# A change to a kernel

A Trainium2 kernel in raw Bass for eight cores. Each change is traced through the code before it is run; then its result is given, and at the end why.

## The inputs

From the reference program:

~~~python
kernel_name = 'mk_conv_seq_d1_conv_nhwc64_785c9d'
~~~

The reference program's inputs, by name, type and shape, before any split over the cores:

~~~text
x: float32 [2, 256, 64, 64]
L0_conv_spiral_eye: float32 [4096, 4096]
L0_conv_despiral_eye: float32 [4096, 4096]
L0_conv_despiral_r_eye: float32 [4096, 4096]
L0_conv_ln_gamma: float32 [256]
L0_conv_ln_beta: float32 [256]
L0_conv_m1_in_proj: float32 [256, 1024]
L0_conv_m1_conv_w: float32 [512, 4]
L0_conv_m1_conv_b: float32 [512]
L0_conv_m1_x_proj: float32 [512, 48]
L0_conv_m1_dt_w: float32 [16, 512]
L0_conv_m1_dt_b: float32 [512]
L0_conv_m1_A_log: float32 [512, 16]
L0_conv_m1_D: float32 [512]
L0_conv_m1_out_proj: float32 [512, 256]
L0_conv_m2_in_proj: float32 [256, 1024]
L0_conv_m2_conv_w: float32 [512, 4]
L0_conv_m2_conv_b: float32 [512]
L0_conv_m2_x_proj: float32 [512, 48]
L0_conv_m2_dt_w: float32 [16, 512]
L0_conv_m2_dt_b: float32 [512]
L0_conv_m2_A_log: float32 [512, 16]
L0_conv_m2_D: float32 [512]
L0_conv_m2_out_proj: float32 [512, 256]
L0_conv_conv_w: float32 [256, 512]
L0_conv_conv_b: float32 [256]
~~~

## The kernel

This version passes the check below. Parts that the changes do not touch are left out, as marked.

~~~python
from contextlib import ExitStack
import concourse.bass as bass
from concourse import mybir
F32 = mybir.dt.float32
BF16 = mybir.dt.bfloat16
I32 = mybir.dt.int32
ALU = mybir.AluOpType
ACT = mybir.ActivationFunctionType
CORES = 8
P = 128
BATCH, DIM, L = 2, 256, 4096
DIRS = 2
SHARES = CORES // BATCH
LO = L // SHARES
DIN, DS, DTR, TAPS = 512, 16, 16, 4
T = 512
NCH = L // T
KD = DIM // P
KI = DIN // P
NT = L // P
NTO = LO // P
NEYE = NT + DIRS * NTO
UNITS = DIRS * NCH
TC = T // P
PAD = TAPS - 1
EPS = 1e-5
SP_CLIP = 40.0
W = 2 * DS
LAG = 2
RING = 5
HALVES = 2
KH = KI // HALVES
PAIRS = DS // 2
STEPS_PER_UNIT = HALVES * PAIRS
BLOCKS = 4
B_RING, C_RING = 2, 3
X_RING = 4
PIECES = 4
PIECE = NT // PIECES
FIND_RING, COUNT_RING = PIECES, 2
EARLY_TILES = 8
EARLY_RING = 16
C_LAG = 2
GATE_AFTER = 7
SILU_AFTER = 5
FLAG_UNIT = UNITS - 1
STEPS = {0: [("x0", 1), ("x1", 1)], 1: [("x2", 1), ("x3", 1)], 2: [("c0", 1)], 3: [("c1", 1)],
         4: [("c2", 1), ("t2", -1), ("t3", -1)], 5: [("c3", 1), ("z0", 0)], 6: [("z1", 0), ("z2", 0)], 7: [("proj", 1)],
         8: [("d0", 1), ("d1", 1)], 10: [("z3", 0)], 11: [("o0", -1)], 12: [("o1", -1)], 13: [("d2", 1), ("d3", 1)],
         15: [("t0", 0), ("t1", 0)]}
MAKE = (2, 0, 9, 0)
LATE_MAKE = (0, 0, 9, 0)
GRAB = (0, 1, 0, 9)
SOFT_AT = {(8, 0): (0, 0), (8, 1): (0, 1), (8, 2): (1, 0), (8, 3): (1, 1), (9, 0): (2, 0), (9, 1): (2, 1),
           (13, 0): (0, 2), (13, 1): (0, 3), (13, 2): (1, 2), (13, 3): (1, 3), (14, 0): (2, 2), (14, 1): (2, 3)}
STEP_SIZES = {9: (0, 1), 14: (2, 3)}
SUMS_AT = {(9, 2): (0, 0, 0), (9, 3): (0, 0, 1), (1, 2): (-1, 1, 0), (1, 3): (-1, 1, 1)}
POOL_TWO = (1, 5, 9, 13)
GATHER_UNITS = 6
def vector_blocks(g):
    n, s = divmod(g, STEPS_PER_UNIT)
    return BLOCKS - 2 if n >= GATHER_UNITS and s in POOL_TWO else BLOCKS - 1
def find_steps():
    at = {EARLY_TILES: 1, EARLY_TILES + 1: 3, EARLY_TILES + 2: 5, EARLY_TILES + 3: 7}
    for i in range(EARLY_TILES + 4, NT):
        n, slot = divmod(i - EARLY_TILES - 2, 4)
        at[i] = n * STEPS_PER_UNIT + (3, 7, 11, 15)[slot]
    for i in range(NT, NEYE):
        n, half = divmod(i - NT, 2)
        at[i] = (n + GATHER_UNITS) * STEPS_PER_UNIT + (7, 15)[half]
    return at
FIND_AT = find_steps()
GATHER_LATER, MOMENTS_LATER, NORM_LATER = 2, 3, 4
TURN_AT = {i: (i // TC - 2) * STEPS_PER_UNIT + (12, 12, 15, 15)[i % TC] for i in range(EARLY_TILES, NT)}
COUNT_STEPS = [n * STEPS_PER_UNIT + s for n in range(UNITS) for s in range(STEPS_PER_UNIT)
               if n >= GATHER_UNITS or s % 2 == 0][:NEYE * PIECES]
COUNT_AT = {g: p for p, g in enumerate(COUNT_STEPS)}
FIND_RELOAD, COUNT_RELOAD = 3, 4
def slot_of(p):
    return p % EARLY_RING if p < PIECES * EARLY_TILES else p % FIND_RING
def before(p):
    return max((o for o in range(p) if slot_of(o) == slot_of(p)), default=None)
def turns(p):
    return sum(slot_of(o) == slot_of(p) for o in range(p + 1))
def block_products(kind, n):
    return [(kind + str(j), n) for j in range(KI)]
TAIL = [("t2", UNITS - 1), ("t3", UNITS - 1), ("o0", UNITS - 1), ("o1", UNITS - 1)]
class Plan:
    def __init__(self, again):
        self.again = again
        first = (block_products("x", 0) + block_products("c", 0) + [("proj", 0)] + block_products("d", 0))
        if not again:
            first = ([("f", 0), ("f", 1), ("f", 2), ("n", 0), ("f", 3), ("n", 1), ("n", 2), ("n", 3)]
                     + block_products("x", 0) + [("f", 4), ("c0", 0), ("c1", 0), ("f", 5), ("c2", 0), ("c3", 0), ("n", 4),
                                                 ("proj", 0), ("n", 5), ("f", 6)] + block_products("d", 0)
                     + [("f", 7), ("n", 6), ("n", 7)])
        self.first = first
        self.products = first + [p for n in range(UNITS) for s in range(STEPS_PER_UNIT) for p in self.step(n, s)] + TAIL
        self.index = {p: i for i, p in enumerate(self.products)}
    def step(self, n, s):
        g = n * STEPS_PER_UNIT + s
        mine = []
        if not self.again:
            mine += [("f", i) for i, at in FIND_AT.items() if at == g and s in (7, 15)]
        mine += [(kind, n + later) for kind, later in STEPS.get(s, []) if 0 <= n + later < UNITS]
        if not self.again:
            mine += [("f", i) for i, at in FIND_AT.items() if at == g and s not in (7, 15)]
            mine += [("n", i) for i, at in TURN_AT.items() if at == g]
            if n == 0 and s in (11, 12):
                mine += [("w" + str(k), s - 11) for k in range(KI)]
            if n == FLAG_UNIT and s == 6:
                mine.append(("flag", 0))
        return mine
class Carve:
    def __init__(self, arena):
        self.arena, self.at = arena, 0
    def take(self, n):
        a = self.arena[:, self.at:self.at + n]
        self.at += n
        assert self.at <= self.arena.shape[1], (self.at, self.arena.shape)
        return a
class Layout:
    def __init__(self, arena):
# ... lines 124 to 143 left out
        self.x_in_words = c.take(2 * KD * T)
        self.x_in = [self.x_in_words[:, b * KD * T:(b + 1) * KD * T].rearrange("p (k n) -> p k n", k=KD) for b in range(2)]
        self.x_pre = c.take(KI * (T + PAD)).rearrange("p (k n) -> p k n", k=KI)
        self.xs = [c.take(KI * T).rearrange("p (k n) -> p k n", k=KI) for _ in range(2)]
        self.zs = [c.take(KI * T).rearrange("p (k n) -> p k n", k=KI) for _ in range(2)]
        self.y_tok = c.take(TC * KH * P).rearrange("p (q n) -> p q n", q=TC)
        self.delta = [c.take(KI * T).rearrange("p (k n) -> p k n", k=KI) for _ in range(2)]
        self.u = c.take(KI * T).rearrange("p (k n) -> p k n", k=KI)
        self.b_bc = [c.take(2 * T) for _ in range(B_RING)]
        self.c_bc = [c.take(2 * T) for _ in range(C_RING)]
        self.proj = c.take(T)
        self.state = [c.take(DS * KI).rearrange("p (s k) -> p s k", s=DS) for _ in range(DIRS)]
        late = c.take(TC * DIM + KI * T)
        self.res = late[:, 0:TC * DIM].rearrange("p (q n) -> p q n", q=TC)
        self.yg = late[:, TC * DIM:].rearrange("p (k n) -> p k n", k=KI)
# ... lines 159 to 182 left out
    def __init__(self, lay, sem, name):
        self.lay = lay
        self.x_ld, self.z_ld, self.proj_ld = sem(name + "w_x_ld"), sem(name + "w_z_ld"), sem(name + "w_proj_ld")
    def load_x(self, queue, t, d):
        queue.dma_start(self.lay.w_in[:, :, 0:DIN], t["in_proj"][d][:, :, 0:DIN]).then_inc(self.x_ld, 16)
    def load_z(self, queue, t, d):
        queue.dma_start(self.lay.w_in[:, :, DIN:], t["in_proj"][d][:, :, DIN:]).then_inc(self.z_ld, 16)
    def load_projections(self, queue, t, d):
        lay = self.lay
        queue.dma_start(lay.w_proj[:, :, 0:W], t["x_proj"][d][:, :, DTR:]).then_inc(self.proj_ld, 16)
        queue.dma_start(lay.w_proj[:, :, W:], t["x_proj"][d][:, :, 0:DTR]).then_inc(self.proj_ld, 16)
        queue.dma_start(lay.w_dt[W:W + DTR], t["dt_w"][d]).then_inc(self.proj_ld, 16)
def build(nc, t):
    with ExitStack() as ctx:
        def sem(name):
            return ctx.enter_context(nc.semaphore(name))
        def psum(name, shape):
            return ctx.enter_context(nc.psum_tensor(name, shape, F32))
        y_ps = psum("y_ps", [P, 2, T])
        da_ps = psum("da_ps", [P, BLOCKS, T])
        g_ps = psum("g_ps", [P, 2, T])
        words = 54 * 1024 - 512 + 300
        arena = ctx.enter_context(nc.sbuf_tensor("arena", [P, words], F32))
        xt_scr = nc.dram_tensor("xt_scr", (NCH, P, KD * T), F32).ap()
        tok_scr = nc.dram_tensor("tok_scr", (DIRS * L, DIM), F32).ap()
        bc_scr = nc.dram_tensor("bc_scr", (UNITS, W, T), F32).ap()
        rows = ctx.enter_context(nc.sbuf_tensor("rows", [P, NEYE], I32))
        perm = ctx.enter_context(nc.sbuf_tensor("perm", [1, 2], I32))
        lay = Layout(arena)
# ... lines 212 to 216 left out
def dense_prologue(nc, t, arena, lay, y_ps, g_ps, xt_scr, perm, sem):
# ... lines 218 to 230 left out
    with nc.Block() as block:
# ... lines 232 to 249 left out
            def normed_transposes(i):
                pe.wait_ge(xn_done, i + 1)
                if i:
                    pe.wait_ge(tr_used, KD * i)
                for h in range(KD):
                    m = nc.tensor.transpose(g_ps[:, 0, h * P:(h + 1) * P], xn[:, i % 2, h * P:(h + 1) * P], ident)
                m.then_inc(tr_done, 1)
# ... lines 257 to 286 left out
        def _(act):
            def take_transposes(i):
                ch, q = divmod(i, TC)
                act.wait_ge(tr_done, i + 1)
                if q == 0 and ch:
                    act.wait_ge(xt_out, 16 * ch)
                for h in range(KD):
                    nc.scalar.activation(xtf[:, h, q * P:(q + 1) * P], g_ps[:, 0, h * P:(h + 1) * P], ACT.Identity,
                                         bias=gb[:, KD + h:KD + h + 1], scale=gb[:, h:h + 1]).then_inc(tr_used, 1)
            gathered = act.value_load(perm[0:1, 0:1], min_val=0, max_val=1)
            with act.If(gathered == 0):
                nc.scalar.preload_act_table_set("natural_log_exp_and_others")
                for i in range(NT):
# ... lines 300 to 302 left out
                    nc.scalar.activation(rstd[:, i % 2:i % 2 + 1], lnv[:, i % 2:i % 2 + 1], ACT.Exp,
                                         scale=-0.5).then_inc(rstd_done, 1)
                    if i:
                        take_transposes(i - 1)
                take_transposes(NT - 1)
def scan_phase(nc, t, lay, y_ps, da_ps, g_ps, xt_scr, tok_scr, bc_scr, rows, perm, got_ld, all_sems, again):
    name = "again_" if again else ""
    def sem(of):
        return all_sems(name + of)
    def once(of):
        return None if again else all_sems(of)
    plan = Plan(again)
    index = plan.index
    ident, hb, x_in, x_pre, xs, zs = lay.ident, lay.hb, lay.x_in, lay.x_pre, lay.xs, lay.zs
    delta, u, y_tok, yg, res, proj, state = lay.delta, lay.u, lay.y_tok, lay.yg, lay.res, lay.proj, lay.state
    b_bc, c_bc, a_neg = lay.b_bc, lay.c_bc, lay.a_neg
    conv_w = [a[:, 0:KI * TAPS].rearrange("p (k a) -> p k a", k=KI) for a in lay.small]
    conv_b = [a[:, KI * TAPS:KI * (TAPS + 1)] for a in lay.small]
    dt_b = [a[:, KI * (TAPS + 1):KI * (TAPS + 2)] for a in lay.small]
    d_skip = [a[:, KI * (TAPS + 2):KI * (TAPS + 3)] for a in lay.small]
    a_log = [a[:, KI * (TAPS + 3):] for a in lay.small]
# ... lines 324 to 337 left out
    made, taken, skipped = sem("made"), sem("taken"), sem("skipped")
    silu_x_done, silu_z_done = sem("silu_x_done"), sem("silu_z_done")
    bc_out, b_ld, c_ld = sem("bc_out"), [sem(f"b_ld{i}") for i in range(B_RING)], [sem(f"c_ld{i}") for i in range(C_RING)]
    soft, delta_ready, u_ready = sem("soft"), sem("delta_ready"), sem("u_ready")
    bu_ready, da_ready, scanned = sem("bu_ready"), sem("da_ready"), sem("scanned")
    saved, hc_vector, hc_pool, summed, gated = sem("saved"), sem("hc_vector"), sem("hc_pool"), sem("summed"), sem("gated")
    res_out, y_out, carried = sem("res_out"), sem("y_out"), sem("carried")
    W_PROJ_LOADS = 16 * 3
    SOFTS = 3 * KI
    LAST0 = NCH - 1
    def took(kind, n):
        return index[kind, n] + 1
    def vector_times_c(g, b):
        return sum(vector_blocks(o) for o in range(g)) + min(b + 1, vector_blocks(g))
    def saves(g):
        return sum(2 if vector_blocks(o) == BLOCKS - 2 else 3 for o in range(g + 1))
    def state_of(g, b):
        n, s = divmod(g, STEPS_PER_UNIT)
        half, pair = divmod(s, PAIRS)
        return state[n // NCH], 2 * pair + b // 2, KH * half + b % 2
    def from_scratch(n):
        return again or n >= NCH
    def eye_source(p):
        i, h = divmod(p, PIECES)
        if i < NT:
            return t["spiral"][i][:, PIECE * h:PIECE * (h + 1), :]
        d, r = divmod(i - NT, NTO)
        half, h = divmod(h, PIECES // 2)
        return t["despiral"][r, 2 * d + half][:, PIECE * h:PIECE * (h + 1), :]
    def load_eye(queue, p):
        o = before(p)
        if o is not None:
            queue.wait_ge(made, index["f", o // PIECES] + 1)
        queue.dma_start(lay.eye[slot_of(p)].rearrange("p (b n) -> p b n", b=PIECE),
                        eye_source(p)).then_inc(eye_ld[slot_of(p)], 16)
    def load_count(queue, p):
        if p >= COUNT_RING:
            queue.wait_ge(counted, p - COUNT_RING + 1)
        else:
            for o in range(EARLY_TILES):
                if slot_of(PIECES * o) == FIND_RING:
                    queue.wait_ge(made, index["f", o] + 1)
        queue.dma_start(lay.counts[p % COUNT_RING].rearrange("p (b n) -> p b n", b=PIECE),
                        eye_source(p)).then_inc(count_ld[p % COUNT_RING], 16)
    def sync_program(sp):
        if not again:
            sp.dma_start(lay.consts, t["consts"][:, 0:9]).then_inc(const_ld, 16)
            sp.dma_start(lay.places, t["consts"][:, 9:]).then_inc(const_ld, 16)
            for p in range(2 * PIECES):
                load_eye(sp, p)
            sp.dma_start(lay.ident, t["ident"]).then_inc(ident_ld, 16)
            sp.dma_start(lay.gb, t["ln"]).then_inc(gb_ld, 16)
            for d in range(DIRS):
                sp.dma_start(lay.small[d], t["small"][d]).then_inc(small_ld, 16)
            for p in range(2 * PIECES, 3 * PIECES):
                load_eye(sp, p)
            weights.load_x(sp, t, 0)
            for p in range(3 * PIECES, 5 * PIECES):
                load_eye(sp, p)
            weights.load_projections(sp, t, 0)
            for p in range(5 * PIECES, (EARLY_TILES + 1) * PIECES):
                load_eye(sp, p)
            weights.load_z(sp, t, 0)
            for d in range(DIRS):
                sp.dma_start(lay.op_t[d], t["out_proj"][d]).then_inc(fold_ld, 16)
                sp.dma_start(lay.cw_t[d], t["conv_w"][d]).then_inc(fold_ld, 16)
            for p in range(COUNT_RING):
                load_count(sp, p)
        else:
            weights.load_x(sp, t, 0)
            weights.load_z(sp, t, 0)
            weights.load_projections(sp, t, 0)
            for b in range(2):
                sp.dma_start(x_in[b], xt_scr[b].rearrange("p (k n) -> p k n", k=KD)).then_inc(x_ld[b], 16)
        for g in range(UNITS * STEPS_PER_UNIT):
            n, s = divmod(g, STEPS_PER_UNIT)
            first = 2 * (s % PAIRS)
            if s == 0:
                sp.wait_ge(bc_out, 16 * (n + 1))
            if g >= B_RING:
                sp.wait_ge(bu_ready, g - B_RING + 1)
            sp.dma_start(b_bc[g % B_RING], bc_scr[n, first:first + 2].rearrange("(o s) t -> o (s t)", o=1).to_broadcast([P, 2 * T])
                         ).then_inc(b_ld[g % B_RING], 16)
            if g >= C_RING:
                sp.wait_ge(hc_pool, g - C_RING + 1)
                sp.wait_ge(hc_vector, vector_times_c(g - C_RING, BLOCKS))
            sp.dma_start(c_bc[g % C_RING], bc_scr[n, DS + first:DS + first + 2].rearrange("(o s) t -> o (s t)", o=1)
                         .to_broadcast([P, 2 * T])).then_inc(c_ld[g % C_RING], 16)
            if not again:
                for i in range(EARLY_TILES, NEYE - 1):
                    if FIND_AT[i] + FIND_RELOAD == g:
                        for h in range(PIECES):
                            load_eye(sp, PIECES * (i + 1) + h)
                p = COUNT_AT.get(g - COUNT_RELOAD)
                if p is not None and p + COUNT_RING < NEYE * PIECES:
                    load_count(sp, p + COUNT_RING)
    def tensor_program(pe):
        def make(kind, n):
            at = index[kind, n]
            bank = g_ps[:, at % 2]
            if at >= 2:
                pe.wait_ge(taken, at - 1)
                was, m = plan.products[at - 2]
                if was[0] == "d":
                    pe.wait_ge(delta_ready, KI * m + int(was[1]) + 1)
            if kind == "f":
                for b in range(NT):
# ... lines 445 to 447 left out
                    if b % PIECE == 0:
                        pe.wait_ge(eye_ld[slot_of(p)], 16 * turns(p))
                    c = b % PIECE
                    high = lay.eye[slot_of(p)][:, c * P:(c + 1) * P].bitcast(BF16)[:, 1::2]
# ... lines 452 to 523 left out
        def sums_at(q, k):
            return y_ps[:, q // 2, (q % 2 * KH + k) * P:(q % 2 * KH + k + 1) * P]
        def sum_block(g, b):
            if b < vector_blocks(g):
                pe.wait_ge(hc_vector, vector_times_c(g, b))
            elif b == vector_blocks(g):
                pe.wait_ge(hc_pool, g + 1)
            last = g % PAIRS == PAIRS - 1 and b // KH == 1
            for q in range(TC):
                m = nc.tensor.matmul(sums_at(q, b % KH), hb[g % RING][:, b, q * P:(q + 1) * P], ident,
                                     is_transpose=True, start=False, stop=last, skip_group_check=True)
            if b == BLOCKS - 1:
                m.then_inc(summed, 1)
        def skips(n, half):
            if n == 0 and half == 0:
                pe.wait_ge(cleared, 1)
            pe.wait_ge(silu_x_done, n + 1)
            for q in range(TC):
                if n or half:
                    pe.wait_ge(y_out, 2 * (HALVES * n + half - 1) + q // 2 + 1)
                for k in range(KH):
                    at = KH * half + k
                    m = nc.tensor.matmul(sums_at(q, k), xs[n % 2][:, at, q * P:(q + 1) * P], lay.skip_diag[n // NCH][:, at],
                                         start=(k == 0 and q % 2 == 0), stop=False, skip_group_check=True)
            m.then_inc(skipped, 1)
        for p in plan.first:
            make(*p)
        for n in range(UNITS):
            for s in range(STEPS_PER_UNIT):
                todo = plan.step(n, s)
                g = n * STEPS_PER_UNIT + s
                for b in range(BLOCKS):
                    for _ in range((LATE_MAKE if s in (10, 15) else MAKE)[b]):
                        if todo:
                            make(*todo.pop(0))
                    if s % PAIRS == LAG and b == 0:
                        skips(n, s // PAIRS)
                    if g >= LAG:
                        sum_block(g - LAG, b)
# ... lines 563 to 568 left out
    def scalar_program(act):
        def take(kind, n):
# ... lines 571 to 574 left out
            if kind == "c0" and n >= 2:
                act.wait_ge(u_ready, HALVES * (n - 1))
                act.wait_ge(skipped, HALVES * (n - 1))
            if kind[0] == "z" and n >= 2:
                act.wait_ge(gated, KI * (n - 2) + int(kind[1]) + 1)
# ... lines 580 to 620 left out
            elif kind[0] == "z":
                a = nc.scalar.activation(zs[n % 2][:, int(kind[1])], bank, ACT.Copy)
            elif kind == "proj":
                a = nc.scalar.activation(proj[0:W + DTR], bank[0:W + DTR], ACT.Copy)
            elif kind[0] == "d":
                j = int(kind[1])
                if n >= 2:
                    act.wait_ge(u_ready, HALVES * (n - 1))
                a = nc.scalar.activation(delta[n % 2][:, j], bank, ACT.Relu, scale=-1.0,
                                         bias=lay.clip_dt[n // NCH][:, j:j + 1])
            elif kind[0] == "t":
                a = nc.scalar.activation(yg[:, int(kind[1])], bank, ACT.Copy)
            else:
                i = int(kind[1])
                a = nc.scalar.activation(res[:, 2 * i:2 * i + 2].rearrange("p q n -> p (q n)"), bank, ACT.Copy)
            a.then_inc(taken, 1)
        def after(kind, n):
            if kind == "proj":
                act.wait_ge(taken, took("proj", n))
                act.dma_start(bc_scr[n], proj[0:W]).then_inc(bc_out, 16)
            elif kind == "o1":
                act.wait_ge(taken, took("o1", n))
                act.dma_start(tok_scr[n * T:(n + 1) * T].rearrange("(q p) n -> p q n", p=P), res).then_inc(res_out, 16)
            elif kind == "n" and n % TC == TC - 1:
                act.wait_ge(taken, took("n", n))
                m = n // TC
                act.dma_start(xt_scr[m], x_in[m % 2].rearrange("p k n -> p (k n)")).then_inc(xt_out, 16)
            elif kind == "x3" and n == LAST0:
                weights.load_x(act, t, 1)
            elif kind == "d3" and n == LAST0:
                weights.load_projections(act, t, 1)
            elif kind == "z3":
                if n + 2 < UNITS and from_scratch(n + 2):
                    m = n + 2
                    if not again:
                        act.wait_ge(xt_out, 16 * NCH)
                    act.dma_start(x_in[m % 2], xt_scr[m if m < NCH else UNITS - 1 - m].rearrange("p (k n) -> p k n", k=KD)
                                  ).then_inc(x_ld[m % 2], 16)
                if n == LAST0:
                    weights.load_z(act, t, 1)
        def count(p):
            act.wait_ge(count_ld[p % COUNT_RING], 16 * (p // COUNT_RING + 1))
            nc.scalar.activation(lay.counts[p % COUNT_RING], lay.counts[p % COUNT_RING], ACT.Exp, scale=-3e38,
                                 accum_out=lay.zeros[:, p:p + 1]).then_inc(counted, 1)
        def normalise(i):
            at = slice(i % X_RING, i % X_RING + 1)
            act.wait_ge(mv_done, i + 1)
            if i >= X_RING:
                act.wait_ge(xn_done, i - X_RING + 1)
            nc.scalar.activation(lay.lnv[:, at], lay.mv[:, i % X_RING, 1:2], ACT.Ln, bias=lay.eps).then_inc(ln_done, 1)
            nc.scalar.activation(lay.neg_mean[:, at], lay.mv[:, i % X_RING, 0:1], ACT.Copy, scale=-1.0).then_inc(neg_done, 1)
            act.wait_ge(ln_done, i + 1)
            nc.scalar.activation(lay.rstd[:, at], lay.lnv[:, at], ACT.Exp, scale=-0.5).then_inc(rstd_done, 1)
            act.wait_ge(neg_done, i + 1)
            act.wait_ge(rstd_done, i + 1)
            nc.scalar.activation(lay.shift[:, at], lay.neg_mean[:, at], ACT.Copy, scale=lay.rstd[:, at]).then_inc(shift_done, 1)
            act.wait_ge(shift_done, i + 1)
            nc.scalar.activation(lay.x_tok[:, i % X_RING], lay.x_tok[:, i % X_RING], ACT.Identity, scale=lay.rstd[:, at],
                                 bias=lay.shift[:, at]).then_inc(xn_done, 1)
        def save_banks(g, b, blocks):
            where, st, k = state_of(g, b)
            act.wait_ge(hc_vector, vector_times_c(g, b + blocks - 1))
            nc.scalar.activation(where[:, st, k:k + blocks], da_ps[:, b:b + blocks, T - 1], ACT.Copy).then_inc(saved, 1)
        def save_buffers(g, b):
            where, st, k = state_of(g, b)
            blocks = BLOCKS - b
            act.wait_ge(scanned, BLOCKS * (g + 1))
            nc.scalar.activation(where[:, st, k:k + blocks], hb[g % RING][:, b:, T - 1], ACT.Copy).then_inc(saved, 1)
        def save_low(g):
            save_banks(g, 0, 2)
        def save_high(g):
            save_buffers(g, vector_blocks(g))
            if vector_blocks(g) == BLOCKS - 1:
                save_banks(g, 2, 1)
        def take_sums(n, half, i):
            act.wait_ge(summed, n * STEPS_PER_UNIT + PAIRS * (half + 1))
            if half and i == 0:
                act.wait_ge(made, took("t1", n))
            elif n and i == 0:
                act.wait_ge(made, took("t3", n - 1))
            nc.scalar.activation(y_tok[:, 2 * i:2 * i + 2].rearrange("p q n -> p (q n)"), y_ps[:, i],
                                 ACT.Copy).then_inc(y_out, 1)
        def silu_x(n):
            act.wait_ge(taken, took("c3", n))
            nc.scalar.activation(xs[n % 2], xs[n % 2], ACT.Silu).then_inc(silu_x_done, 1)
        def silu_z(n):
            act.wait_ge(taken, took("z3", n))
            nc.scalar.activation(zs[n % 2], zs[n % 2], ACT.Silu).then_inc(silu_z_done, 1)
        def softplus(f, j, n):
            block = delta[n % 2][:, j]
            if f == 1:
                act.wait_ge(taken, took("d" + str(j), n))
                nc.scalar.activation(block, block, ACT.Exp, scale=-1.0, bias=lay.clip).then_inc(soft, 1)
            else:
                act.wait_ge(soft, 2 * (KI * n + j // 2 * 2) + j % 2 + 1)
                nc.scalar.activation(block, block, ACT.Ln, bias=1.0).then_inc(soft, 1)
        def taps_on_diagonals(d):
            for k in range(KI):
                for a in range(TAPS):
                    m = nc.scalar.activation(lay.conv_diag[:, k, a], ident, ACT.Copy, scale=conv_w[d][:, k, a:a + 1])
            m.then_inc(diag_ready, 1)
        def softplus_pair(n, j):
            for of in (j, j + 1):
                take("d" + str(of), n)
                after("d" + str(of), n)
            for f in (1, 2):
                for of in (j, j + 1):
                    softplus(f, of, n)
# ... lines 729 to 779 left out
            silu_x(0)
            nc.scalar.preload_act_table_set("natural_log_exp_and_others")
            take("proj", 0)
            after("proj", 0)
            softplus_pair(0, 0)
            softplus_pair(0, 2)
        for n in range(UNITS):
            front = n + 1 < UNITS
            for s in range(STEPS_PER_UNIT):
                todo = plan.step(n, s)
                g = n * STEPS_PER_UNIT + s
                if s % PAIRS == 0:
                    act.wait_ge(delta_ready, KI * n + KH * (s // PAIRS + 1))
                for b in range(BLOCKS):
                    if g and b == 0:
                        save_low(g - 1)
                    if g and b == 2:
                        save_high(g - 1)
                    if g and b % 2 == 0:
                        act.wait_ge(saved, saves(g - 2) + (1 if b == 0 else saves(g - 1) - saves(g - 2)))
                    if g and b < vector_blocks(g - 1):
                        act.wait_ge(hc_vector, vector_times_c(g - 1, b))
                    elif g:
                        act.wait_ge(scanned, BLOCKS * (g - 1) + b + 1)
                    _, st, k = state_of(g, b)
                    nc.scalar.activation(da_ps[:, b], delta[n % 2][:, k], ACT.Exp,
                                         scale=a_neg[n // NCH][:, k, st:st + 1]).then_inc(da_ready, 1)
                    if (s, b) in SUMS_AT:
                        back, half, i = SUMS_AT[s, b]
                        if n + back >= 0:
                            take_sums(n + back, half, i)
                    if front and (s, b) in SOFT_AT:
                        f, j = SOFT_AT[s, b]
                        if f == 0:
                            p = todo.pop(0)
                            assert p == ("d" + str(j), n + 1)
                            take(*p)
                            after(*p)
                        else:
                            softplus(f, j, n + 1)
                    for _ in range(GRAB[b]):
                        if not todo:
                            break
                        p = todo.pop(0)
                        take(*p)
                        after(*p)
                    if b == 1 and not again:
                        for i in range(EARLY_TILES, NT):
                            if FIND_AT[i] + NORM_LATER == g:
                                normalise(i)
                    if b == 2 and not again and g in COUNT_AT:
                        count(COUNT_AT[g])
                assert not todo
                if front and s == SILU_AFTER:
                    silu_x(n + 1)
                    if n:
                        silu_z(n - 1)
                    nc.scalar.preload_act_table_set("natural_log_exp_and_others")
                if n == LAST0 - 1 and s == SILU_AFTER + 1:
                    act.wait_ge(made, took("c3", LAST0))
                    taps_on_diagonals(1)
                if not front and s in (SILU_AFTER, SILU_AFTER + 5):
                    silu_z(UNITS - 2 if s == SILU_AFTER else UNITS - 1)
                    nc.scalar.preload_act_table_set("natural_log_exp_and_others")
                if not again and n == FLAG_UNIT and s == 4:
                    act.wait_ge(hit_ready, 1)
                    act.wait_ge(counted, NEYE * PIECES)
                    for d, tiles in enumerate((slice(0, NT), slice(NT, NEYE))):
                        size = (tiles.stop - tiles.start)
                        cells = slice(tiles.start * PIECES, tiles.stop * PIECES)
                        nc.scalar.activation(lay.hit[:, tiles], lay.hit[:, tiles], ACT.Identity, bias=lay.minus_one,
                                             accum_out=lay.misses[:, 2 * d:2 * d + 1]).then_inc(missed, 1)
                        nc.scalar.activation(lay.zeros[:, cells], lay.zeros[:, cells],
                                             ACT.Identity, bias=lay.minus_zeros,
                                             accum_out=lay.misses[:, 2 * d + 1:2 * d + 2]).then_inc(missed, 1)
        save_low(UNITS * STEPS_PER_UNIT - 1)
        save_high(UNITS * STEPS_PER_UNIT - 1)
        for i in range(2):
            take_sums(UNITS - 1, 1, i)
        for p in TAIL:
            take(*p)
            after(*p)
        act.wait_ge(res_out, 16 * UNITS)
    def gpsimd_program(pool):
        def times_c(g):
            first = vector_blocks(g)
            h = hb[g % RING][:, first:]
            pool.wait_ge(saved, saves(g))
            pool.wait_ge(c_ld[g % C_RING], 16 * (g // C_RING + 1))
            nc.gpsimd.tensor_tensor(h, h, c_bc[g % C_RING][:, T:].unsqueeze(1).to_broadcast([P, BLOCKS - first, T]),
                                    ALU.mult).then_inc(hc_pool, 1)
        def times_step(n, half):
            blocks = slice(KH * half, KH * (half + 1))
            pool.wait_ge(silu_x_done, n + 1)
            pool.wait_ge(delta_ready, KI * n + KH * (half + 1))
            if n:
                pool.wait_ge(bu_ready, (n - 1) * STEPS_PER_UNIT + PAIRS * (half + 1))
            nc.gpsimd.tensor_tensor(u[:, blocks], delta[n % 2][:, blocks], xs[n % 2][:, blocks], ALU.mult).then_inc(u_ready, 1)
        def gate(n, k):
            pool.wait_ge(taken, took(f"t{k}", n))
            pool.wait_ge(silu_z_done, n + 1)
            nc.gpsimd.tensor_tensor(yg[:, k], yg[:, k], zs[n % 2][:, k], ALU.mult).then_inc(gated, 1)
        def gather_x(i):
            pool.wait_ge(rows_ready, 2 * (i + 1))
            if i >= X_RING:
                pool.wait_ge(made, took("n", i - X_RING))
            pool.indirect_dma_start(lay.x_tok[:, i % X_RING], None, t["x_tok"],
                                    bass.IndirectOffsetOnAxis(ap=rows[:, i:i + 1], axis=0)).then_inc(x_got[i % X_RING], 16)
        def gather_value(i):
            pool.wait_ge(rows_ready, 2 * (i + 1))
            pool.indirect_dma_start(lay.vals[:, i:i + 1], None, t["eyes"].rearrange("i p (l o) -> (i p l) o", o=1),
                                    bass.IndirectOffsetOnAxis(ap=lay.offs[:, i:i + 1], axis=0),
                                    element_offset=i * P * L).then_inc(value_got, 16)
        if not again:
# ... lines 894 to 896 left out
            gather_x(EARLY_TILES - 1)
            pool.wait_ge(made, took("f", EARLY_TILES - 1))
        else:
            times_step(0, 0)
        for n in range(UNITS):
            for s in range(STEPS_PER_UNIT):
# ... lines 903 to 920 left out
                if not again:
# ... lines 922 to 928 left out
                    if n == FLAG_UNIT and s == 2:
                        pool.wait_ge(value_got, 16 * NEYE)
                        nc.gpsimd.tensor_scalar(lay.hit, lay.vals, 1.0, None, ALU.is_equal).then_inc(hit_ready, 1)
                    if n == FLAG_UNIT and s == 10:
                        pool.wait_ge(taken, took("flag", 0))
                        pool.wait_ge(fault_done, 1)
                        nc.gpsimd.tensor_scalar(perm[:, 0:2], lay.fault[0:1], 0.0, None, ALU.is_equal).then_inc(perm_set, 1)
        for g in range(UNITS * STEPS_PER_UNIT - C_LAG, UNITS * STEPS_PER_UNIT):
            times_c(g)
# ... lines 938 to 941 left out
                                        bass.IndirectOffsetOnAxis(ap=rows[:, NT + i:NT + i + 1], axis=0)
                                        ).then_inc(got_ld[i], 16)
    def vector_program(dve):
        def step_sizes(n, j, at):
            bank = g_ps[:, at % 2]
            dve.wait_ge(soft, 2 * (KI * n + j // 2 * 2) + 2 + j % 2 + 1)
            nc.vector.scalar_tensor_tensor(delta[n % 2][:, j], bank, dt_b[n // NCH][:, j:j + 1], delta[n % 2][:, j],
                                           ALU.add, ALU.max).then_inc(delta_ready, 1)
        def moments(i):
            dve.wait_ge(x_got[i % X_RING], 16 * (i // X_RING + 1))
            if i >= 2:
                dve.wait_ge(mv_done, i - 1)
            nc.vector.bn_stats(lay.stats[:, i % 2], lay.x_tok[:, i % X_RING]).then_inc(stat_done, 1)
            dve.wait_ge(stat_done, i + 1)
            if i >= X_RING:
                dve.wait_ge(xn_done, i - X_RING + 1)
            nc.vector.bn_aggr(lay.mv[:, i % X_RING], lay.stats[:, i % 2]).then_inc(mv_done, 1)
        def scan(g, b):
            where, st, k = state_of(g, b)
            if b == 0:
                dve.wait_ge(bu_ready, g + 1)
                if g >= STEPS_PER_UNIT:
                    dve.wait_ge(saved, saves(g - STEPS_PER_UNIT))
            dve.wait_ge(da_ready, BLOCKS * g + b + 1)
            h = da_ps[:, b] if b < vector_blocks(g) else hb[g % RING][:, b]
            nc.vector.tensor_tensor_scan(h, da_ps[:, b], hb[g % RING][:, b], where[:, st, k:k + 1],
                                         ALU.mult, ALU.add).then_inc(scanned, 1)
        def times_c(g, b):
            dve.wait_ge(c_ld[g % C_RING], 16 * (g // C_RING + 1))
            dve.wait_ge(scanned, BLOCKS * g + b + 1)
            nc.vector.tensor_tensor(hb[g % RING][:, b], da_ps[:, b], c_bc[g % C_RING][:, b // 2 * T:(b // 2 + 1) * T],
                                    ALU.mult).then_inc(hc_vector, 1)
# ... lines 974 to 1026 left out
        def _(sp):
            if not again:
                sync_program(sp)
            else:
                gathered = sp.value_load(perm[0:1, 0:1], min_val=0, max_val=1)
                with sp.If(gathered == 0):
                    sync_program(sp)
        @block.tensor
        def _(pe):
            if not again:
                tensor_program(pe)
            else:
                gathered = pe.value_load(perm[0:1, 0:1], min_val=0, max_val=1)
                with pe.If(gathered == 0):
                    tensor_program(pe)
        @block.scalar
        def _(act):
            if not again:
                scalar_program(act)
            else:
                gathered = act.value_load(perm[0:1, 0:1], min_val=0, max_val=1)
                with act.If(gathered == 0):
                    scalar_program(act)
        @block.gpsimd
        def _(pool):
            if not again:
                gpsimd_program(pool)
            else:
                gathered = pool.value_load(perm[0:1, 0:1], min_val=0, max_val=1)
                with pool.If(gathered == 0):
                    gpsimd_program(pool)
        @block.vector
        def _(dve):
            if not again:
                vector_program(dve)
            else:
                gathered = dve.value_load(perm[0:1, 0:1], min_val=0, max_val=1)
                with dve.If(gathered == 0):
                    vector_program(dve)
def epilogue(nc, t, arena, lay, y_ps, tok_scr, rows, perm, got_ld, sem):
# ... lines 1067 to 1071 left out
    NB = 4
# ... lines 1073 to 1094 left out
        def _(pool):
            gathered = pool.value_load(perm[0:1, 1:2], min_val=0, max_val=1)
            with pool.If(gathered == 1):
                for i in range(NTO):
                    at = NT + NTO + i
                    pool.indirect_dma_start(got[1][:, i], None, tok_scr,
                                            bass.IndirectOffsetOnAxis(ap=rows[:, at:at + 1], axis=0)
                                            ).then_inc(got_ld[i], 16)
        @block.scalar
        def _(act):
            for i in range(NTO):
                act.wait_ge(out_ready, i + 1)
                act.dma_start(t["out"][i * P:(i + 1) * P, :], out_sb[:, i]).then_inc(out_st, 16)
            act.wait_ge(out_st, 16 * NTO)
# ... lines 1109 to 1137 left out
def kernel(**inputs):
# ... lines 1139 to 1141 left out
    def blocks(a):
        return a.reshape(-1, P, a.shape[-1]).transpose(1, 0, 2)
    def both(f):
        return np.ascontiguousarray(np.stack([f("m1"), f("m2")]))
# ... lines 1146 to 1151 left out
    consts = np.concatenate([np.tile(np.array(fixed, np.float32), (P, 1)), L * lane[:, None], places.reshape(P, -1)], 1)
# ... lines 1153 to 1185 left out
    for k, a in cores[0].items():
        aps[k] = nc.dram_tensor(k + "_dram", a.shape, mybir.dt.from_np(a.dtype), kind="ExternalInput").ap()
    aps["out"] = nc.dram_tensor("out_dram", (LO, DIM), F32, kind="ExternalOutput").ap()
# ... lines 1189 to 1194 left out
~~~

## The check

Each version is built for the chip and then run in the instruction-level simulator with its race detector on. The run must end, and the outputs must be finite and agree with the reference within bounds. A version can fail by a data race, a semaphore race, a deadlock, NaN or inf, wrong values, a read of memory that it has not written, or a refusal by the build. The simulator fills memory that was never written with NaN and refuses most reads of bytes that still belong to an earlier tile.

## Change 1, to the kernel above

~~~diff
--- before.py
+++ after.py
@@ -37,9 +37,9 @@
 X_RING = 4
 PIECES = 4
 PIECE = NT // PIECES
-FIND_RING, COUNT_RING = PIECES, 2
+FIND_RING, COUNT_RING = PIECES, 3
 EARLY_TILES = 8
-EARLY_RING = 16
+EARLY_RING = FIND_RING + COUNT_RING + 10
 C_LAG = 2
 GATE_AFTER = 7
 SILU_AFTER = 5
@@ -50,7 +50,9 @@
          15: [("t0", 0), ("t1", 0)]}
 MAKE = (2, 0, 9, 0)
 LATE_MAKE = (0, 0, 9, 0)
-GRAB = (0, 1, 0, 9)
+LATE_STEPS = (10, 15)
+GRAB = (0, 0, 1, 9)
+GRAB_LATE = (1, 9, 0, 0)
 SOFT_AT = {(8, 0): (0, 0), (8, 1): (0, 1), (8, 2): (1, 0), (8, 3): (1, 1), (9, 0): (2, 0), (9, 1): (2, 1),
            (13, 0): (0, 2), (13, 1): (0, 3), (13, 2): (1, 2), (13, 3): (1, 3), (14, 0): (2, 2), (14, 1): (2, 3)}
 STEP_SIZES = {9: (0, 1), 14: (2, 3)}
@@ -71,11 +73,11 @@
     return at
 FIND_AT = find_steps()
 GATHER_LATER, MOMENTS_LATER, NORM_LATER = 2, 3, 4
-TURN_AT = {i: (i // TC - 2) * STEPS_PER_UNIT + (12, 12, 15, 15)[i % TC] for i in range(EARLY_TILES, NT)}
+TURN_AT = {i: (i // TC - 2) * STEPS_PER_UNIT + 12 for i in range(EARLY_TILES, NT)}
 COUNT_STEPS = [n * STEPS_PER_UNIT + s for n in range(UNITS) for s in range(STEPS_PER_UNIT)
                if n >= GATHER_UNITS or s % 2 == 0][:NEYE * PIECES]
 COUNT_AT = {g: p for p, g in enumerate(COUNT_STEPS)}
-FIND_RELOAD, COUNT_RELOAD = 3, 4
+FIND_RELOAD, COUNT_RELOAD = 3, 3
 def slot_of(p):
     return p % EARLY_RING if p < PIECES * EARLY_TILES else p % FIND_RING
 def before(p):
@@ -147,7 +149,8 @@
         self.xs = [c.take(KI * T).rearrange("p (k n) -> p k n", k=KI) for _ in range(2)]
         self.zs = [c.take(KI * T).rearrange("p (k n) -> p k n", k=KI) for _ in range(2)]
         self.y_tok = c.take(TC * KH * P).rearrange("p (q n) -> p q n", q=TC)
-        self.delta = [c.take(KI * T).rearrange("p (k n) -> p k n", k=KI) for _ in range(2)]
+        self.delta_low = c.take(KH * T).rearrange("p (k n) -> p k n", k=KH)
+        self.delta_high = [c.take(KH * T).rearrange("p (k n) -> p k n", k=KH) for _ in range(2)]
         self.u = c.take(KI * T).rearrange("p (k n) -> p k n", k=KI)
         self.b_bc = [c.take(2 * T) for _ in range(B_RING)]
         self.c_bc = [c.take(2 * T) for _ in range(C_RING)]
@@ -314,7 +317,7 @@
     plan = Plan(again)
     index = plan.index
     ident, hb, x_in, x_pre, xs, zs = lay.ident, lay.hb, lay.x_in, lay.x_pre, lay.xs, lay.zs
-    delta, u, y_tok, yg, res, proj, state = lay.delta, lay.u, lay.y_tok, lay.yg, lay.res, lay.proj, lay.state
+    u, y_tok, yg, res, proj, state = lay.u, lay.y_tok, lay.yg, lay.res, lay.proj, lay.state
     b_bc, c_bc, a_neg = lay.b_bc, lay.c_bc, lay.a_neg
     conv_w = [a[:, 0:KI * TAPS].rearrange("p (k a) -> p k a", k=KI) for a in lay.small]
     conv_b = [a[:, KI * TAPS:KI * (TAPS + 1)] for a in lay.small]
@@ -351,6 +354,10 @@
         return sum(vector_blocks(o) for o in range(g)) + min(b + 1, vector_blocks(g))
     def saves(g):
         return sum(2 if vector_blocks(o) == BLOCKS - 2 else 3 for o in range(g + 1))
+    def delta_half(n, half):
+        return lay.delta_high[n % 2] if half else lay.delta_low
+    def delta(n, j):
+        return delta_half(n, j // KH)[:, j % KH]
     def state_of(g, b):
         n, s = divmod(g, STEPS_PER_UNIT)
         half, pair = divmod(s, PAIRS)
@@ -374,9 +381,8 @@
         if p >= COUNT_RING:
             queue.wait_ge(counted, p - COUNT_RING + 1)
         else:
-            for o in range(EARLY_TILES):
-                if slot_of(PIECES * o) == FIND_RING:
-                    queue.wait_ge(made, index["f", o] + 1)
+            o = max(q for q in range(PIECES * EARLY_TILES) if slot_of(q) == FIND_RING + p)
+            queue.wait_ge(made, index["f", o // PIECES] + 1)
         queue.dma_start(lay.counts[p % COUNT_RING].rearrange("p (b n) -> p b n", b=PIECE),
                         eye_source(p)).then_inc(count_ld[p % COUNT_RING], 16)
     def sync_program(sp):
@@ -409,7 +415,7 @@
             weights.load_projections(sp, t, 0)
             for b in range(2):
                 sp.dma_start(x_in[b], xt_scr[b].rearrange("p (k n) -> p k n", k=KD)).then_inc(x_ld[b], 16)
-        for g in range(UNITS * STEPS_PER_UNIT):
+        def load_b(g):
             n, s = divmod(g, STEPS_PER_UNIT)
             first = 2 * (s % PAIRS)
             if s == 0:
@@ -418,11 +424,16 @@
                 sp.wait_ge(bu_ready, g - B_RING + 1)
             sp.dma_start(b_bc[g % B_RING], bc_scr[n, first:first + 2].rearrange("(o s) t -> o (s t)", o=1).to_broadcast([P, 2 * T])
                          ).then_inc(b_ld[g % B_RING], 16)
+        def load_c(g):
+            n, s = divmod(g, STEPS_PER_UNIT)
+            first = DS + 2 * (s % PAIRS)
             if g >= C_RING:
                 sp.wait_ge(hc_pool, g - C_RING + 1)
                 sp.wait_ge(hc_vector, vector_times_c(g - C_RING, BLOCKS))
-            sp.dma_start(c_bc[g % C_RING], bc_scr[n, DS + first:DS + first + 2].rearrange("(o s) t -> o (s t)", o=1)
+            sp.dma_start(c_bc[g % C_RING], bc_scr[n, first:first + 2].rearrange("(o s) t -> o (s t)", o=1)
                          .to_broadcast([P, 2 * T])).then_inc(c_ld[g % C_RING], 16)
+        for g in range(UNITS * STEPS_PER_UNIT):
+            load_b(g)
             if not again:
                 for i in range(EARLY_TILES, NEYE - 1):
                     if FIND_AT[i] + FIND_RELOAD == g:
@@ -431,6 +442,9 @@
                 p = COUNT_AT.get(g - COUNT_RELOAD)
                 if p is not None and p + COUNT_RING < NEYE * PIECES:
                     load_count(sp, p + COUNT_RING)
+            if g:
+                load_c(g - 1)
+        load_c(UNITS * STEPS_PER_UNIT - 1)
     def tensor_program(pe):
         def make(kind, n):
             at = index[kind, n]
@@ -553,7 +567,7 @@
                 todo = plan.step(n, s)
                 g = n * STEPS_PER_UNIT + s
                 for b in range(BLOCKS):
-                    for _ in range((LATE_MAKE if s in (10, 15) else MAKE)[b]):
+                    for _ in range((LATE_MAKE if s in LATE_STEPS else MAKE)[b]):
                         if todo:
                             make(*todo.pop(0))
                     if s % PAIRS == LAG and b == 0:
@@ -624,9 +638,12 @@
                 a = nc.scalar.activation(proj[0:W + DTR], bank[0:W + DTR], ACT.Copy)
             elif kind[0] == "d":
                 j = int(kind[1])
-                if n >= 2:
+                if n and j < KH:
+                    act.wait_ge(u_ready, HALVES * (n - 1) + 1)
+                    act.wait_ge(da_ready, BLOCKS * (STEPS_PER_UNIT * (n - 1) + PAIRS))
+                elif n >= 2:
                     act.wait_ge(u_ready, HALVES * (n - 1))
-                a = nc.scalar.activation(delta[n % 2][:, j], bank, ACT.Relu, scale=-1.0,
+                a = nc.scalar.activation(delta(n, j), bank, ACT.Relu, scale=-1.0,
                                          bias=lay.clip_dt[n // NCH][:, j:j + 1])
             elif kind[0] == "t":
                 a = nc.scalar.activation(yg[:, int(kind[1])], bank, ACT.Copy)
@@ -707,7 +724,7 @@
             act.wait_ge(taken, took("z3", n))
             nc.scalar.activation(zs[n % 2], zs[n % 2], ACT.Silu).then_inc(silu_z_done, 1)
         def softplus(f, j, n):
-            block = delta[n % 2][:, j]
+            block = delta(n, j)
             if f == 1:
                 act.wait_ge(taken, took("d" + str(j), n))
                 nc.scalar.activation(block, block, ACT.Exp, scale=-1.0, bias=lay.clip).then_inc(soft, 1)
@@ -783,10 +800,14 @@
             after("proj", 0)
             softplus_pair(0, 0)
             softplus_pair(0, 2)
+        late = []
         for n in range(UNITS):
             front = n + 1 < UNITS
             for s in range(STEPS_PER_UNIT):
                 todo = plan.step(n, s)
+                if s in LATE_STEPS:
+                    late, todo = todo, late
+                    assert not todo
                 g = n * STEPS_PER_UNIT + s
                 if s % PAIRS == 0:
                     act.wait_ge(delta_ready, KI * n + KH * (s // PAIRS + 1))
@@ -802,7 +823,7 @@
                     elif g:
                         act.wait_ge(scanned, BLOCKS * (g - 1) + b + 1)
                     _, st, k = state_of(g, b)
-                    nc.scalar.activation(da_ps[:, b], delta[n % 2][:, k], ACT.Exp,
+                    nc.scalar.activation(da_ps[:, b], delta(n, k), ACT.Exp,
                                          scale=a_neg[n // NCH][:, k, st:st + 1]).then_inc(da_ready, 1)
                     if (s, b) in SUMS_AT:
                         back, half, i = SUMS_AT[s, b]
@@ -817,17 +838,23 @@
                             after(*p)
                         else:
                             softplus(f, j, n + 1)
+                    for _ in range(GRAB_LATE[b]):
+                        if not late or s in LATE_STEPS:
+                            break
+                        p = late.pop(0)
+                        take(*p)
+                        after(*p)
                     for _ in range(GRAB[b]):
                         if not todo:
                             break
                         p = todo.pop(0)
                         take(*p)
                         after(*p)
-                    if b == 1 and not again:
+                    if b == 3 and not again:
                         for i in range(EARLY_TILES, NT):
                             if FIND_AT[i] + NORM_LATER == g:
                                 normalise(i)
-                    if b == 2 and not again and g in COUNT_AT:
+                    if b == 1 and not again and g in COUNT_AT:
                         count(COUNT_AT[g])
                 assert not todo
                 if front and s == SILU_AFTER:
@@ -838,7 +865,7 @@
                 if n == LAST0 - 1 and s == SILU_AFTER + 1:
                     act.wait_ge(made, took("c3", LAST0))
                     taps_on_diagonals(1)
-                if not front and s in (SILU_AFTER, SILU_AFTER + 5):
+                if not front and s in (SILU_AFTER, SILU_AFTER + 6):
                     silu_z(UNITS - 2 if s == SILU_AFTER else UNITS - 1)
                     nc.scalar.preload_act_table_set("natural_log_exp_and_others")
                 if not again and n == FLAG_UNIT and s == 4:
@@ -852,6 +879,9 @@
                         nc.scalar.activation(lay.zeros[:, cells], lay.zeros[:, cells],
                                              ACT.Identity, bias=lay.minus_zeros,
                                              accum_out=lay.misses[:, 2 * d + 1:2 * d + 2]).then_inc(missed, 1)
+        for p in late:
+            take(*p)
+            after(*p)
         save_low(UNITS * STEPS_PER_UNIT - 1)
         save_high(UNITS * STEPS_PER_UNIT - 1)
         for i in range(2):
@@ -874,7 +904,7 @@
             pool.wait_ge(delta_ready, KI * n + KH * (half + 1))
             if n:
                 pool.wait_ge(bu_ready, (n - 1) * STEPS_PER_UNIT + PAIRS * (half + 1))
-            nc.gpsimd.tensor_tensor(u[:, blocks], delta[n % 2][:, blocks], xs[n % 2][:, blocks], ALU.mult).then_inc(u_ready, 1)
+            nc.gpsimd.tensor_tensor(u[:, blocks], delta_half(n, half), xs[n % 2][:, blocks], ALU.mult).then_inc(u_ready, 1)
         def gate(n, k):
             pool.wait_ge(taken, took(f"t{k}", n))
             pool.wait_ge(silu_z_done, n + 1)
@@ -945,7 +975,7 @@
         def step_sizes(n, j, at):
             bank = g_ps[:, at % 2]
             dve.wait_ge(soft, 2 * (KI * n + j // 2 * 2) + 2 + j % 2 + 1)
-            nc.vector.scalar_tensor_tensor(delta[n % 2][:, j], bank, dt_b[n // NCH][:, j:j + 1], delta[n % 2][:, j],
+            nc.vector.scalar_tensor_tensor(delta(n, j), bank, dt_b[n // NCH][:, j:j + 1], delta(n, j),
                                            ALU.add, ALU.max).then_inc(delta_ready, 1)
         def moments(i):
             dve.wait_ge(x_got[i % X_RING], 16 * (i // X_RING + 1))
~~~

### Trace

**1. The diff, in order.**
- `COUNT_RING` 2→3, `EARLY_RING` 16→17: eye slots, count slots, their load semaphores.
- `LATE_STEPS`, `GRAB`, `GRAB_LATE`: the steps and blocks at which ScalarE empties the two `g_ps` banks.
- `TURN_AT`: all four `n` products of a chunk at step 12.
- `COUNT_RELOAD` 4→3.
- `delta` becomes one low half and two high halves, with helpers `delta_half` and `delta`.
- `load_count`: a new wait for the first three pieces.
- `load_b` and `load_c` split; the C load trails by one step.
- New waits before `d0`/`d1`.
- `late` list, `normalise` at b=3, `count` at b=1, last `silu_z` one step later, leftovers taken after the loop.

**2. Space.** `delta` was 2·4·512 = 4096 words and is now 1024 + 2·1024 = 3072. A count piece is 8·128 = 1024 words, so a third one costs what was saved. The slot placement is in left-out lines. `EARLY_RING - FIND_RING - COUNT_RING` is 10 before and after, so the number of slots placed elsewhere is unchanged.

**3. Early slots.** For p<32 the slot is p%17. p=17 follows p=0 and waits for f0; p=31 has slot 14 and follows p=14 (f3). For p=32..34, `before` gives 17, 18, 19 (f4); for p=35 it gives 20 (f5). The pieces of f6 and f7 (24..31) are issued before these, and `proj` weights before p=20, so f4 and f5 need nothing later on the SP queue. `turns` counts with the same `slot_of`, so semaphore values match the occupants.

**4. First counts.** `slot_of(q) == FIND_RING + p` gives q=21, 22, 23, all of f5. Are these the last occupants? 21+17=38 is outside the early range and later pieces use slots 0..3, so yes. The wait on `made` for f5 closes it.

**5. Count ring in steady state.** Piece p+3 loads at SP iteration G+3, where G is p's step, after `counted` p+1. From unit 6 counts run every step, so count p+3 is at step G+3, b=1. Can SP reach that load? `load_b(G+3)` needs bu(G), and the preceding `load_c(G+1)` needs the uses of c(G-2). Both lie before ScalarE's step G+3. At the change of pace, the count at step 94 enables the one at 98, loaded at 97. There are 48 count steps in units 0..5 and 144 through unit 14, total 192, so the final wait at unit 15 step 4 is met.

**6. B and C loads.** Iteration g issues b(g), then c(g-1), which waits for uses of c(g-4). c(g) itself follows `load_b(g+1)`, needing bu(g-2), and possibly a count or `f` at step g-2. None needs c(g). The final `load_c(255)` closes the sequence; slot and semaphore counts are unchanged.

**7. Single low delta.** `state_of` gives half 0 for steps 0..7, so unit n-1's dA reads of blocks 0 and 1 end at step 7. `d0` of n is taken at (8,0). The wait `BLOCKS * (STEPS_PER_UNIT * (n - 1) + PAIRS)` is 32 for n=1 and 96 for n=2: exactly those exponentials completed. The other reader is Pool's `times_step(n-1, 0)`. Its increment is number 2(n-1)+1: 1 for n=1, 3 for n=2, 29 for n=15. That is the value waited for.

**8. Earlier VectorE write to the low half.** `step_sizes(n-1, 0/1)` is ordered by ScalarE's `delta_ready` wait of KI·(n-1)+2 at s=0. High blocks keep two buffers and the old wait. Shapes agree: `delta_half` is [P,2,T] against `u[:, blocks]` [P,2,T].

**9. Order of takes.** Step 10's `z3` goes into `late` and is taken at step 11, b=0; step 11's own list starts at b=2. Step 15's list [f, t0, t1] is taken at the next step 0: f at b=0, the rest at b=1, before x0 at b=2. `SOFT_AT` pops at 8 and 13, where `late` is empty. The swap at 10 and 15 also finds it empty, so the assertion holds. The longest ordinary list is unit 0 step 12: four `n` and four `w`, 8 against 1+9 grabs.

**10. Does TensorE block on a late take?** At step 15, b=2, `t1` needs `f` taken, which occurs at ScalarE step 16, b=0. By then sums through step 12 are issued and only the rest of 13 waits. With RING=5, hb for step 16 reuses step 11. ScalarE's route there runs through scans and C products of step 15, needing no later sum. Whether VectorE waits for that `f` during step 15 lies in left-out lines and stays open. At step 11, b=0, the second product may need `z3` taken, available at ScalarE step 11, b=0.

**11. `take_sums` now precedes the first grab.** At step 17, b=2, ScalarE waits for `summed` 16, issued by TensorE at step 17, b=3. Before that TensorE makes x2 and x3, needing x0 and x1 taken; those are grabbed at step 16, b=2 and b=3. Step 9 has no product. Step 2's `skips` needs `y_out` from (1,2) and (1,3), and `c0` needs x2, taken after the sums at (1,2). No cycle.

**12. `TURN_AT`.** Tile 11 is found at step 7, gathered at 9, reduced at 10, normalised at step 11, b=3, and turned at 12. Tile 15 does the same in unit 1, and tile 31 in unit 5. Tile 12 is gathered at step 13 after `made` n8. Are unit n's reads of `x_in` over when chunk n+2 overwrites it? `z3` precedes `n` in `plan.products`. The Trainium skill says matmuls complete in program order, and `made` for `n` follows.

**13. Tail.** `silu_z(15)` moves to the end of step 11, after `z3` is taken. t0 and t1 of unit 15 are taken after the loop, before `take_sums` and `TAIL`. `after("z3")` still waits for all eight `xt_out` transfers, the last from unit 5. Pool's gates are in left-out lines.

**14. Weighing.** No printed line yields a race, bad slot count or cycle. The riskiest new access is the `d0`/`d1` overwrite of `delta_low`, closed by the paired waits on `u_ready` and `da_ready`. The remaining doubt is an unseen wait on a late-taken product and the unseen layout. The forecast is a pass.

Verdict before the run: it passes the check (chance of passing: 83 in 100).

### Result

The version passed the check. It also gave the right result on a Trainium2 chip.

## Why change 1 passed

A near version deadlocked:

~~~text
DeadlockException: Deadlock detected!
simulate(): machine quiescent with 45 timeline(s) still parked — deadlock:
  core 0 I-11220: parked on SemWait { wait: SyncWait { sync_type: semaphore, id: 165, ant_name: Some("taken"), wait_mode: sem_ge_imm, wait_value: Some(449), wait_reg: None }, receive_overhead_ns: 29 }
  core 0 I-18313: parked on SemWait { wait: SyncWait { sync_type: semaphore, id: 165, ant_name: Some("taken"), wait_mode: sem_ge_imm, wait_value: Some(449), wait_reg: None }, receive_overhead_ns: 8 }
[cut]
~~~

From that version to this one:

~~~diff
--- before.py
+++ after.py
@@ -866,5 +866,5 @@
                     act.wait_ge(made, took("c3", LAST0))
                     taps_on_diagonals(1)
-                if not front and s in (SILU_AFTER, SILU_AFTER + 5):
+                if not front and s in (SILU_AFTER, SILU_AFTER + 6):
                     silu_z(UNITS - 2 if s == SILU_AFTER else UNITS - 1)
                     nc.scalar.preload_act_table_set("natural_log_exp_and_others")
~~~

The easiest place to break is unit 15. `LATE_STEPS` moves the `z3` product from ScalarE's `todo` at step 10 into `late`, and `GRAB_LATE` takes it at step 11, block 0. `silu_z(n)` first executes `act.wait_ge(taken, took("z3", n))`, and in the printed code only ScalarE's own takes raise `taken`. The changed line, `s in (SILU_AFTER, SILU_AFTER + 6)`, puts `silu_z(15)` at the end of step 11, after that take.

The near version kept `SILU_AFTER + 5`, the end of step 10. The plan of the first pass has 29 opening products and 413 more through unit 14. Then t2, t3, z0, z1, z2 and flag have indices 442 to 447, and `z3` has 448. Hence `took("z3", 15)` is 449, the value in the message. ScalarE waits for its own later increment. The other wait for 449 is likely TensorE making `o1` of unit 14 (index 450, `pe.wait_ge(taken, at - 1)`). The message names neither engine.

In the earlier kernel `GRAB = (0, 1, 0, 9)` took `z3` within step 10, so `+ 5` was safe there. The rule comes from the code: an in-order queue cannot wait for its own later increment.

The trace in hindsight. The forecast was right. Step 13 decided it: `silu_z(15)` runs after `z3` is taken; step 9 gives the take at step 11, block 0. Step 14 ranked the `delta_low` overwrite as riskier, though its waits (32 and 96; 1, 3 and 29) recount correctly.

Step 5 is false: "`load_b(G+3)` needs bu(G)". With `B_RING` 2 the wait is `bu_ready` G+2, so bu(G+1).
Step 6 is false: "`load_b(g+1)`, needing bu(g-2)". The wait is `bu_ready` g, so bu(g-1). Neither slip creates a cycle.

Steps 2, 10 and 13 left layout, VectorE's wait and Pool's gates to left-out lines. The pass settles, for this run, that the build accepts the layout and no deadlock arises from the late `f` take.

To carry over. When a product's take is deferred on an in-order engine, find every wait on that same engine for its count, including special branches for the last unit, and check that each stands after the deferred take.
